# Two transformer layers with attention, gated feed-forward and adapter feed-forward

A Trainium2 kernel in raw Bass, and a series of changes to it. Each change is traced through the code, then its result is given.

The kernel runs two layers over 2048 tokens, each as a chain of phases: projections, attention, output projection and a feed-forward. In `project`, PE fills six `acc` banks, ScalarE, VectorE and GpSimd split the "split" outputs into bf16 `parts`, ScalarE copies the "v" outputs to `vout`, and sync stores the slices to DRAM while counting `stored`. In `attention`, PE makes row scores for the next group and key scores for the present one; VectorE takes row maxima, `turn_max` transposes them into one of three `st_ps` banks, and GpSimd and sync bring them back as extra rows of `qst`. The list `takes` numbers the uses of the `st_ps` banks within a group (the opening `turn_max` comes before them), and `taken` and `used_before` turn that number into counts of `st_made` (PE has written) and `st_used` (ScalarE has read). Within a phase, ordering between engines is by such semaphore counts.

## The inputs

The reference program's inputs, by name, type and shape:

~~~text
L0_attn_x: float32 [2, 1024, 512]
L0_attn_w_q: float32 [512, 512]
L0_attn_w_k: float32 [512, 512]
L0_attn_w_v: float32 [512, 512]
L0_attn_w_o: float32 [512, 512]
L0_ffn_gate_w: int32 [1376, 512]
L0_ffn_gate_s: float32 [1376, 1]
L0_ffn_up_w: int32 [1376, 512]
L0_ffn_up_s: float32 [1376, 1]
L0_ffn_down_w: int32 [512, 1376]
L0_ffn_down_s: float32 [512, 1]
L1_attn_Wqkv: float32 [512, 544]
L1_attn_Wo: float32 [512, 512]
L1_ffn_W: float32 [512, 512]
L1_ffn_b: float32 [512]
L1_ffn_A: float32 [8, 512, 16]
L1_ffn_B: float32 [8, 16, 512]
L1_ffn_p_scores: float32 [8]
~~~

## The kernel

This version passes the check below. Parts that the changes do not touch are left out, as marked.

~~~python
from contextlib import ExitStack
import numpy as np
import concourse.bass as bass
from concourse import mybir
F32 = mybir.dt.float32
F32R = mybir.dt.float32r
BF16 = mybir.dt.bfloat16
I32 = mybir.dt.int32
ALU = mybir.AluOpType
ACT = mybir.ActivationFunctionType
AX = mybir.AxisListType
P = 128
BATCH, SEQ, D = 2, 1024, 512
TOK = BATCH * SEQ
NT = TOK // P
DC = D // P
BLK = 512
NB = TOK // BLK
TB = BLK // P
HEADS, HD = 32, 16
GH = 4
NG = HEADS // GH
ITS = BATCH * NG
HALF = 512
KT = SEQ // P
QT = HALF // P
SCALE = HD ** -0.5
FF = 1376
FT = -(-FF // P)
FLAST = FF - (FT - 1) * P
LN_EPS = 1e-5
ER = 128
CLAMP, NORM_EPS = 0.5, 1e-6
Q_PARTS = (0, 0, 0, 1, 1, 2)
K_PARTS = (0, 1, 2, 0, 1, 0)
MAIN = HD * len(Q_PARTS)
ALIBI = 9
SHIFT = 3
def widths(causal, half):
    out = []
    for kt in range(KT):
        first = kt * P - half * HALF
        if causal and first >= HALF:
            break
        diagonal = causal and first >= 0
        out.append((first if diagonal else 0, diagonal))
    return out
def settle(engine, passed):
    engine.sem_inc(passed, 1)
# ... lines 50 to 71 left out
def load_block(sp, n, x, nb, free=None):
    if nb:
        sp.wait_ge(n.loaded, 16 * nb)
    if free:
        sp.wait_ge(*free)
    sp.dma_start(n.x[:, nb % 2, :, :], x[BLK * nb:BLK * (nb + 1), :].rearrange("(t p) d -> p t d", p=P)
                 ).then_inc(n.loaded, 16)
# ... lines 79 to 142 left out
    def count(self, k):
        return self.order.index(k) + 1
    def parts(self, k, c, cols):
        return self.high[k][:, c, cols], self.low[k][:, c, cols]
class Residual:
    def __init__(self, sb, sems, tag):
# ... lines 149 to 152 left out
        self.summed, self.meaned, self.padded, self.rooted, self.inverted, self.normed, self.added = (
            sems(n) for n in ("y_stats", "y_mean", "y_var_eps", "y_root", "y_rstd", "y_normed", "x_added"))
        self.stored = sems("x_stored")
def residual_vector(dve, r, y, t):
    dve.bn_stats(r.stats[:, :], y).then_inc(r.summed, 1)
# ... lines 158 to 174 left out
def store_block(sp, r, n, out, nb):
    sp.wait_ge(r.added, TB * (nb + 1))
    if nb:
        sp.wait_ge(r.stored, 16 * nb)
    sp.dma_start(out[BLK * nb:BLK * (nb + 1), :].rearrange("(t p) d -> p t d", p=P), n.x[:, nb % 2, :, :]
                 ).then_inc(r.stored, 16)
def project(nc, sb, ps, sems, tag, x, ident, w_aps, outputs, constants=()):
    n_out = len(outputs)
    splits = [u for u, o in enumerate(outputs) if o[0] == "split"]
    vs = [u for u, o in enumerate(outputs) if o[0] == "v"]
    ns, nv = len(splits), len(vs)
    n = Norm(sb, ps, sems, tag)
    parts = sb(f"parts{tag}", [P, ns, 3, BLK], BF16)
    rest = sb(f"rest{tag}", [P, ns, BLK], F32)
    vout = sb(f"vout{tag}", [P, TB, D if nv == TB else outputs[vs[0]][3]], F32)
    w = Weights(sb, sems, tag, w_aps)
    acc = ps(f"acc_ps{tag}", [P, 6, BLK], F32)
    made = sems("product_made")
    passed = sems("pool_passed")
    hi_out, rest_out, mid_out, low_out = (sems(k) for k in (
        "part0_ready", "rest_ready", "part1_ready", "parts_ready"))
    v_out, const_loaded = sems("v_ready"), sems("constants_loaded")
    stored = [sems(f"stored{i}") for i in range(3)]
    assert n_out % 3 == 0
    def stores(u, nb):
        return stored[u % 3], 16 * (nb * (n_out // 3) + u // 3 + 1)
    def bank_free(u, nb, first):
        if u < 6 and first:
            return None
        q, b = (u - 6, nb) if u >= 6 else (n_out + u - 6, nb - 1)
        return (rest_out, b * ns + splits.index(q) + 1) if q in splits else (v_out, b * nv + vs.index(q) + 1)
    with nc.Block() as block:
        @block.sync
        def _(sp):
            for dst, src in constants:
                sp.dma_start(dst, src).then_inc(const_loaded, 16)
            load_block(sp, n, x, 0)
            w.load(sp)
            load_block(sp, n, x, 1)
            def store(nb, first):
                for u, o in enumerate(outputs):
                    if u in splits:
                        s = splits.index(u)
                        sp.wait_ge(low_out, nb * ns + s + 1)
                        src = parts[o[3]:o[3] + o[4], s, :, :]
                    else:
                        s = vs.index(u)
                        sp.wait_ge(v_out, nb * nv + s + 1)
                        src = vout[:, :, :] if o[4] else vout[:, s, :].rearrange("p (g c) -> p g c", g=NG)
                    if not (first and u < 3):
                        sp.wait_ge(*(stores(u - 3, nb) if u >= 3 else stores(n_out + u - 3, nb - 1)))
                    sp.dma_start(o[-1](nb, s), src).then_inc(stored[u % 3], 16)
            for nb in range(NB):
                if nb + 2 < NB:
                    load_block(sp, n, x, nb + 2, (n.normed, TB * (nb + 1)))
                store(nb, nb == 0)
            for u in range(n_out - 3, n_out):
                sp.wait_ge(*stores(u, NB - 1))
        @block.vector
        def _(dve):
            def rests(nb, which):
                for s in which:
                    u = splits[s]
                    o = outputs[u]
                    rows = slice(o[3], o[3] + o[4])
                    dve.wait_ge(hi_out, nb * ns + s + 1)
                    if nb:
                        dve.wait_ge(low_out, (nb - 1) * ns + s + 1)
                    dve.scalar_tensor_tensor(out=rest[rows, s, :], in0=acc[rows, u % 6, :], scalar=o[5],
                                             in1=parts[rows, s, 0, :], op0=ALU.mult, op1=ALU.subtract
                                             ).then_inc(rest_out, 1)
            norm_vector(dve, n, 0)
            w.split_low(dve, w.order[:1])
            norm_low(dve, n, 0)
            w.split_low(dve, w.order[1:])
            for nb in range(NB):
                if nb < NB - 1:
                    norm_vector(dve, n, nb + 1)
                rests(nb, range(0, 4))
                if nb < NB - 1:
                    norm_low(dve, n, nb + 1)
                rests(nb, range(4, ns))
        @block.gpsimd
        def _(pool):
            with pool.Fori(0, NB) as nb:
                for s, u in enumerate(splits):
                    o = outputs[u]
                    rows = slice(o[3], o[3] + o[4])
                    if o[4] < P:
                        pool.wait_ge(low_out, nb * ns + s)
                    pool.wait_ge(rest_out, nb * ns + s + 1)
                    settle(pool, passed)
                    pool.tensor_copy(parts[rows, s, 1, :], rest[rows, s, :]).then_inc(mid_out, 1)
                    pool.wait_ge(mid_out, nb * ns + s + 1)
                    pool.tensor_tensor(parts[rows, s, 2, :], rest[rows, s, :], parts[rows, s, 1, :],
                                       ALU.subtract).then_inc(low_out, 1)
                    if o[4] < P:
                        pool.wait_ge(low_out, nb * ns + s + 1)
                        settle(pool, passed)
        @block.scalar
        def _(act):
            def copies(nb, us, first):
                for u in us:
                    o = outputs[u]
                    act.wait_ge(made, nb * n_out + u + 1)
                    if not first:
                        act.wait_ge(*stores(u, nb - 1))
                    if u in splits:
                        rows = slice(o[3], o[3] + o[4])
                        act.activation(parts[rows, splits.index(u), 0, :], acc[rows, u % 6, :], ACT.Copy,
                                       scale=o[5]).then_inc(hi_out, 1)
                    elif o[4]:
                        act.activation(vout[:, :, :], acc[:, u % 6, 0:TB * o[3]].rearrange(
                            "p (t c) -> p t c", t=TB), ACT.Copy).then_inc(v_out, 1)
                    else:
                        act.activation(vout[:, vs.index(u), :], acc[:, u % 6, :], ACT.Copy).then_inc(v_out, 1)
            norm_root(act, n, 0)
            w.split_high(act, w.order[:1])
            norm_high(act, n, 0)
            w.split_high(act, w.order[1:])
            for nb in range(NB):
                if nb < NB - 1:
                    norm_root(act, n, nb + 1)
                copies(nb, range(0, 4), nb == 0)
                if nb < NB - 1:
                    norm_high(act, n, nb + 1)
                copies(nb, range(4, n_out), nb == 0)
        @block.tensor
        def _(pe):
            def products(nb, us, first):
                for u in us:
                    o = outputs[u]
                    if first:
                        pe.wait_ge(w.ready, w.count(o[1]))
                    old = bank_free(u, nb, first)
                    if old:
                        pe.wait_ge(*old)
                    bank = acc[:, u % 6, :]
                    if u in splits:
                        for c in range(DC):
                            ins = split_product(pe, bank, w.parts(o[1], c, slice(o[2], o[2] + P)), n.parts(nb, c),
                                                c == 0, c == DC - 1)
                    else:
                        for k, t in enumerate(range(TB) if o[4] else [vs.index(u)]):
                            for c in range(DC):
                                ins = split_product(pe, bank[:, k * o[3]:(k + 1) * o[3]],
                                                    n.parts(nb, c, slice(t * P, (t + 1) * P)),
                                                    w.parts(o[1], c, slice(o[2], o[2] + o[3])),
                                                    c == 0, c == DC - 1)
                    ins.then_inc(made, 1)
            if constants:
                pe.wait_ge(const_loaded, 16 * len(constants))
            norm_turn(pe, n, ident, 0)
            for nb in range(NB):
                pe.wait_ge(n.ready, TB * (nb + 1))
                products(nb, range(0, 4), nb == 0)
                if nb < NB - 1:
                    norm_turn(pe, n, ident, nb + 1)
                products(nb, range(4, n_out), nb == 0)
def attention(nc, sb, ps, sems, tag, causal, qparts, kparts, vrows, ot, ident, ident_bf, mask_q, mask_k, fixed_k, bias_q):
    bias_rows = ALIBI if causal else 0
    top = MAIN + bias_rows
    rows = top + SHIFT
    kh = 1 if causal else GH
    qst = sb(f"q_stack{tag}", [rows, 3, 2, GH, HALF], BF16)
    kst = sb(f"k_stack{tag}", [rows, 3, kh, SEQ], BF16)
# ... lines 341 to 350 left out
    o_ps = ps(f"o_ps{tag}", [P, HALF], F32)
    stacks, v_in, v_set, fixed = sems("stacks_loaded"), sems("v_loaded"), sems("v_spread"), sems("fixed_rows")
    scored, maxed = sems("row_scores_ready"), sems("row_max_ready")
    st_made, st_used = sems("key_scores_ready"), sems("key_scores_used")
    m_neg, m_part0, m_rest, m_part1, m_parts, m_rows = (sems(n) for n in (
        "max_negated", "max_part0", "max_rest", "max_part1", "max_parts_ready", "max_rows_ready"))
    pv_done, o_out = sems("probs_used"), sems("o_copied")
    passed, sp_passed = sems("pool_passed"), sems("sp_passed")
    steps = [(half, kt, *w) for half in range(2) for kt, w in enumerate(widths(causal, half))]
    n_steps = len(steps)
    first_of = [next(i for i, s in enumerate(steps) if s[0] == half) for half in range(2)]
    row_units = [[(half, qt, h) for qt in range(QT) for h in range(GH)] for half in range(2)]
    units_at = [[] for _ in steps]
    for half in range(2):
        mine = [i for i, s in enumerate(steps) if s[0] == half]
        mine = mine[:-1] if causal and half else mine
        for n, unit in enumerate(row_units[half]):
            units_at[mine[n * len(mine) // len(row_units[half])]].append((half * GH * QT + n, *unit))
    turn_at = [f + (0 if causal else 1) for f in first_of]
    takes = []
    for i, s in enumerate(steps):
        takes += [("exp", i, h) for h in range(GH)]
        if i == turn_at[s[0]]:
            takes.append(("max", s[0], 0))
    where = {t: n for n, t in enumerate(takes)}
    n_takes = len(takes)
    def is_last(it, k=1):
        return isinstance(it, int) and it >= ITS - k
    def bank_of(n):
        return n % 3
    skipped = where[("max", 1, 0)]
    def taken(it, n):
        return 1 + n_takes * it + n + 1 - (1 if is_last(it) and n >= skipped else 0)
    def used_before(it, n):
        m = max(x for x in range(-n_takes, n) if bank_of(x % n_takes) == bank_of(n)
                and not (is_last(it) and x == skipped))
        if m < 0:
            return max(1 + n_takes * it + m + 1, 1) if isinstance(it, int) else 1 + n_takes * it + m + 1
        return taken(it, m)
    def max_take(n):
        group, half = n
        if half == 1:
            return taken(group, where[("max", 0, 0)])
        if isinstance(group, int) and group == 0:
            return 1
        return taken(group - 1, where[("max", 1, 0)])
    ring = 4
    n_loads = 16 * (3 * len(Q_PARTS) + (2 if causal else 0))
    loop = range(1, ITS - 3)
    assert len(loop) % 3 == 0 and n_steps % ring == 0
    def run(engine, body):
        body(0, 0, False)
        with engine.Fori(0, len(loop) // 3) as i:
            for r in range(3):
                body(3 * i + 1 + r, (1 + r) % 3, True)
        for it in range(ITS - 3, ITS):
            body(it, it % 3, True)
    def key_width(half, qt):
        return (half * QT + qt + 1) * P if causal else SEQ
    with nc.Block() as block:
        @block.sync
        def _(sp):
            def load_stacks(it, buf):
                for r, (a, b) in enumerate(zip(Q_PARTS, K_PARTS)):
                    dst = slice(HD * r, HD * r + HD)
                    for half in range(2):
                        sp.dma_start(qst[dst, buf, half, :, :], qparts(a, it, half)).then_inc(stacks, 16)
                    sp.dma_start(kst[dst, buf, :, :], kparts(b, it)).then_inc(stacks, 16)
                if causal:
                    for half in range(2):
                        sp.dma_start(qst[MAIN:top, buf, half, :, :], bias_q(it, half)).then_inc(stacks, 16)
            def load_v(it):
                sp.dma_start(vload[:, :, :, :].rearrange("p k h d -> p k (h d)"), vrows(it)).then_inc(v_in, 16)
            def max_rows(n, half, buf):
                sp.wait_ge(m_parts, n + 1)
                for p in range(SHIFT):
                    sp.dma_start(qst[top + p:top + p + 1, buf, half, :, :].rearrange(
                        "r h (q c) -> r (h q) c", c=P), mparts[:, p, :]).then_inc(m_rows, 16)
            def body(it, buf, before):
                if before:
                    sp.wait_ge(st_made, 1 + n_takes * it)
                max_rows(2 * it + 1, 1, buf)
                if not is_last(it, 2):
                    sp.wait_ge(stacks, n_loads * (it + 2))
                    settle(sp, sp_passed)
                    load_stacks(it + 2, (buf + 2) % 3)
                if not is_last(it):
                    sp.wait_ge(v_set, it + 2)
                    settle(sp, sp_passed)
                    load_v(it + 1)
                if not is_last(it):
                    max_rows(2 * it + 2, 0, (buf + 1) % 3)
            for buf in range(3):
                for h in range(kh):
                    sp.dma_start(kst[MAIN:rows, buf, h, :], fixed_k[ALIBI - bias_rows:, :]).then_inc(fixed, 16)
            load_stacks(0, 0)
            load_v(0)
            sp.wait_ge(stacks, n_loads)
            load_stacks(1, 1)
            max_rows(0, 0, 0)
            run(sp, body)
            sp.wait_ge(m_rows, 16 * SHIFT * 2 * ITS)
        @block.gpsimd
        def _(pool):
            def spread(it, before):
                pool.wait_ge(v_in, 16 * (it + 1))
# ... lines 457 to 460 left out
            def split_max(n, turned, before):
# ... lines 462 to 475 left out
                pool.tensor_tensor(mparts[:, 2, :], mrest[:, :], mparts[:, 1, :], ALU.subtract).then_inc(m_parts, 1)
            def body(it, before, last):
                spread(it, before)
                split_max(2 * it + 1, (it, 1), True)
                if not last:
                    split_max(2 * it + 2, (it + 1, 0), True)
            pool.memset(vone[:, :, :, :], 1.0).then_inc(v_set, 1)
            pool.wait_ge(v_set, 1)
            split_max(0, (0, 0), False)
            body(0, False, False)
            with pool.Fori(1, ITS - 1) as it:
                body(it, True, False)
            body(ITS - 1, True, True)
        @block.scalar
        def _(act):
            def body(it, before, last):
                for n, (kind, i, h) in enumerate(takes):
                    if kind == "max" and last and i == 1:
                        continue
                    act.wait_ge(st_made, taken(it, n))
                    if kind == "max":
                        act.wait_ge(m_neg, 2 * it + 1 + i)
                        act.activation(mrow[:, :], st_ps[0:GH * QT, bank_of(n), 0:P],
                                       ACT.Copy).then_inc(st_used, 1)
                        continue
                    first = steps[i][2]
                    if h == 0 and (before or i >= ring):
                        act.wait_ge(pv_done, n_steps * it + i - ring + 1)
                    act.activation(probs[:, (i % ring) * GH + h, first:HALF], st_ps[:, bank_of(n), first:HALF],
                                   ACT.Exp).then_inc(st_used, 1)
            act.wait_ge(st_made, 1)
            act.activation(mrow[:, :], st_ps[0:GH * QT, 2, 0:P], ACT.Copy).then_inc(st_used, 1)
            body(0, False, False)
            with act.Fori(1, ITS - 1) as it:
                body(it, True, False)
            body(ITS - 1, True, True)
        @block.vector
        def _(dve):
            def maximum(group, n, half, qt, h):
                dve.wait_ge(scored, 2 * GH * QT * group + n + 1)
                dve.reduce_max(maxes[:, half, h * QT + qt:h * QT + qt + 1],
                               s_ps[:, n % 2, 0:key_width(half, qt)], AX.X).then_inc(maxed, 1)
            def copy_o(it, half):
                dve.wait_ge(pv_done, n_steps * it + (first_of[1] if half == 0 else n_steps))
                dve.tensor_copy(ot(it, half), o_ps[:, :]).then_inc(o_out, 1)
            def body(it, before, last):
                for i in range(n_steps):
                    for n, half, qt, h in units_at[i] if not last else ():
                        if n == half * GH * QT:
                            dve.wait_ge(st_made, max_take((it, half)))
                        maximum(it + 1, n, half, qt, h)
                    if i == 0 and before:
                        copy_o(it - 1, 1)
                    if i == first_of[1]:
                        copy_o(it, 0)
            for half in range(2):
                for n, (_, qt, h) in enumerate(row_units[half]):
                    maximum(0, half * GH * QT + n, half, qt, h)
            body(0, False, False)
            with dve.Fori(1, ITS - 1) as it:
                body(it, True, False)
            body(ITS - 1, True, True)
            copy_o(ITS - 1, 1)
        @block.tensor
        def _(pe):
            def row_scores(group, buf, n, half, qt, h):
                if not (isinstance(group, int) and group == 0 and n < 2):
                    pe.wait_ge(maxed, 2 * GH * QT * group + n - 1)
                q = qst[0:top, buf, half, h, qt * P:(qt + 1) * P]
                width = key_width(half, qt)
                for a in range(0, width, HALF):
                    b = min(a + HALF, width)
                    masked = causal and b == width
                    ins = pe.matmul(s_ps[:, n % 2, a:b], q, kst[0:top, buf, h % kh, a:b],
                                    start=True, stop=not masked)
                    if masked:
                        ins = pe.matmul(s_ps[:, n % 2, width - P:width], ident_bf[:, :], mask_q[:, :],
                                        start=False, stop=True)
                ins.then_inc(scored, 1)
            def turn_max(group, half, bank):
                pe.wait_ge(maxed, 2 * GH * QT * group + (half + 1) * GH * QT)
                pe.matmul(st_ps[0:GH * QT, bank, 0:P], maxes[:, half, :], ident[:, :],
                          start=True, stop=True).then_inc(st_made, 1)
            def values(it, i):
                half, kt, first, _ = steps[i]
                if i == 0:
                    pe.wait_ge(v_set, it + 2)
                if kt == 0 and not (isinstance(it, int) and it == 0 and half == 0):
                    pe.wait_ge(o_out, 2 * it + half)
                last = i == n_steps - 1 or steps[i + 1][0] != half
                pe.wait_ge(st_used, taken(it, where[("exp", i, GH - 1)]))
                for h in range(GH):
                    ins = pe.matmul(o_ps[32 * h:32 * h + 32, first:HALF], vone[:, kt, h % kh, :],
                                    probs[:, (i % ring) * GH + h, first:HALF], start=kt == 0, stop=last)
                ins.then_inc(pv_done, 1)
            def body(it, buf, before):
                last = is_last(it)
                if not last:
                    pe.wait_ge(stacks, n_loads * (it + 2))
                for i, (half, kt, first, diagonal) in enumerate(steps):
                    if i == first_of[half]:
                        pe.wait_ge(m_rows, 16 * SHIFT * (2 * it + half + 1))
                    units = [] if last else list(units_at[i])
                    spacing = -(-len(units) // 2)
                    for h in range(GH):
                        n = where[("exp", i, h)]
                        pe.wait_ge(st_used, used_before(it, n))
                        bank = st_ps[:, bank_of(n), :]
                        ins = pe.matmul(bank[:, first:HALF], kst[0:rows, buf, h % kh, kt * P:(kt + 1) * P],
                                        qst[0:rows, buf, half, h, first:HALF], start=True, stop=not diagonal)
                        if diagonal:
                            ins = pe.matmul(bank[:, first:first + P], ident_bf[:, :], mask_k[:, :],
                                            start=False, stop=True)
                        ins.then_inc(st_made, 1)
                        if h % 2:
                            for unit in units[:spacing]:
                                row_scores(it + 1, (buf + 1) % 3, *unit)
                            units = units[spacing:]
                    if i == 0 and before:
                        values(it - 1, n_steps - 1)
                    if i > 0:
                        values(it, i - 1)
                    if i == turn_at[half] and not (last and half == 1):
                        n = where[("max", half, 0)]
                        pe.wait_ge(st_used, used_before(it, n))
                        turn_max(it + half, 1 - half, bank_of(n))
            pe.wait_ge(stacks, n_loads)
            pe.wait_ge(v_set, 1)
            pe.wait_ge(fixed, 16 * 3 * kh)
            for half in range(2):
                for n, (_, qt, h) in enumerate(row_units[half]):
                    row_scores(0, 0, half * GH * QT + n, half, qt, h)
                if half == 0:
                    turn_max(0, 0, 2)
            run(pe, body)
            values(ITS - 1, n_steps - 1)
def output(nc, sb, ps, sems, tag, x, x_out, ident, ot, wo_ap):
    w = Weights(sb, sems, tag, {"wo": wo_ap})
# ... lines 614 to 624 left out
    with nc.Block() as block:
        @block.sync
        def _(sp):
            w.load(sp)
            for nb in range(NB + 1):
                if nb < NB:
                    if nb:
                        sp.wait_ge(x_loaded, 16 * nb)
                    if nb >= 2:
                        sp.wait_ge(r.stored, 16 * (nb - 1))
                    sp.dma_start(xt[:, nb % 2, :, :], x[BLK * nb:BLK * (nb + 1), :].rearrange(
                        "(t p) d -> p t d", p=P)).then_inc(x_loaded, 16)
                if nb:
                    sp.wait_ge(r.added, TB * nb)
                    if nb > 1:
                        sp.wait_ge(r.stored, 16 * (nb - 1))
                    sp.dma_start(x_out[BLK * (nb - 1):BLK * nb, :].rearrange("(t p) d -> p t d", p=P),
                                 xt[:, (nb - 1) % 2, :, :]).then_inc(r.stored, 16)
            sp.wait_ge(r.stored, 16 * NB)
        @block.tensor
        def _(pe):
            def turn(t):
                if t >= 2:
                    pe.wait_ge(scaled, t - 1)
                for g in range(NG):
                    ins = pe.transpose(a_ps[:, t % 2, g, :], ot(t // (SEQ // P), g, t % (SEQ // P)), ident[:, :])
                ins.then_inc(turned, 1)
            turn(0)
            for t in range(NT):
                pe.wait_ge(scaled, t + 1)
                if t >= 2:
                    pe.wait_ge(ready, t - 1)
                for c in range(DC):
                    ins = pe.transpose(b_ps[:, t % 2, c, :], on[:, c * P:(c + 1) * P], ident[:, :])
                ins.then_inc(back, 1)
                if t < NT - 1:
                    turn(t + 1)
                if t == 0:
                    pe.wait_ge(w.ready, 1)
                pe.wait_ge(ready, t + 1)
                if t >= 2:
                    pe.wait_ge(r.normed, t - 1)
                for c in range(DC):
                    ins = split_product(pe, y_ps[:, t % 2, :], (onh[:, c, :], onl[:, c, :]),
                                        w.parts("wo", c, slice(0, D)), c == 0, c == DC - 1)
                ins.then_inc(made, 1)
        @block.vector
        def _(dve):
            def scale(t):
                dve.wait_ge(turned, t + 1)
                sums = a_ps[:, t % 2, :, :].rearrange("p g (h c) -> p (g h) c", h=GH)
                dve.reciprocal(recip[:, :], sums[:, :, HD]).then_inc(inverted, 1)
                dve.wait_ge(inverted, t + 1)
                if t:
                    dve.wait_ge(back, t)
                dve.tensor_tensor(on[:, :].rearrange("p (h c) -> p h c", c=HD), sums[:, :, 0:HD],
                                  recip[:, :].rearrange("p (h a) -> p h a", a=1).broadcast_to([P, HEADS, HD]),
                                  ALU.mult).then_inc(scaled, 1)
            scale(0)
            w.split_low(dve, w.order)
            for t in range(NT):
                dve.wait_ge(high_out, t + 1)
                if t:
                    dve.wait_ge(made, t)
                dve.tensor_tensor(onl[:, :, :], b_ps[:, t % 2, :, :], onh[:, :, :].bitcast(F32),
                                  ALU.subtract).then_inc(ready, 1)
                if t < NT - 1:
                    scale(t + 1)
                if t:
                    residual_vector(dve, r, y_ps[:, (t - 1) % 2, :], t - 1)
            dve.wait_ge(made, NT)
            residual_vector(dve, r, y_ps[:, (NT - 1) % 2, :], NT - 1)
        @block.scalar
        def _(act):
            w.split_high(act, w.order)
            for t in range(NT):
                act.wait_ge(back, t + 1)
                if t:
                    act.wait_ge(made, t)
                act.activation(onh[:, :, :], b_ps[:, t % 2, :, :], ACT.Copy).then_inc(high_out, 1)
                if t:
                    residual_root(act, r, t - 1)
            residual_root(act, r, NT - 1)
        @block.gpsimd
        def _(pool):
            for t in range(NT):
                if t % TB == 0:
                    pool.wait_ge(x_loaded, 16 * (t // TB + 1))
                residual_add(pool, r, xt[:, t // TB % 2, t % TB, :], t)
def gated_ffn(nc, sb, ps, sems, tag, x, x_out, ident, gate_w, gate_s, up_w, up_s, down_w, down_s):
    n, r = Norm(sb, ps, sems, tag, buffers=1), Residual(sb, sems, tag)
    HW = FF // 2
# ... lines 717 to 742 left out
    def landing(i):
        src = pieces[i][0]
        return land[0:src.shape[0], i % 2, 0:src.shape[1]]
    def slots(b):
        return range(n_gate_up + 2 * b, min(n_gate_up + 2 * b + 2, len(pieces)))
    with nc.Block() as block:
        @block.sync
        def _(sp):
            load_block(sp, n, x, 0)
            for i in range(len(pieces)):
                if i >= 2:
                    sp.wait_ge(w_low, i - 1)
                sp.dma_start(landing(i), pieces[i][0]).then_inc(landed[i % 2], 16)
                if i == 4:
                    for dst, src in ((sg, gate_s), (su, up_s), (ds, down_s)):
                        sp.dma_start(dst[:, :], src).then_inc(s_loaded, 16)
            load_block(sp, n, x, 1)
            for nb in range(NB):
                store_block(sp, r, n, x_out, nb)
                if nb + 2 < NB:
                    load_block(sp, n, x, nb + 2, (r.stored, 16 * (nb + 1)))
            sp.wait_ge(r.stored, 16 * NB)
        @block.gpsimd
        def _(pool):
            for t in range(NT):
                residual_add(pool, r, n.x[:, t // TB % 2, t % TB, :], t)
        @block.scalar
        def _(act):
            def high(i):
                act.wait_ge(landed[i % 2], 16 * (i // 2 + 1))
                act.activation(pieces[i][1], landing(i), ACT.Copy).then_inc(w_high, 1)
            norm_root(act, n, 0)
            norm_high(act, n, 0)
            for i in range(n_gate_up):
                high(i)
            act.wait_ge(s_loaded, 16 * 3)
            for nb in range(NB):
                for j, k in enumerate(frows):
                    c = nb * FT + j
                    act.wait_ge(g_made, c + 1)
                    if c:
                        act.wait_ge(h_out, c)
                    act.activation(silu[0:k, :], g_ps[0:k, :], ACT.Silu, scale=sg[0:k, j:j + 1]).then_inc(silu_out, 1)
                    act.wait_ge(h_out, c + 1)
                    if c >= 2:
                        act.wait_ge(y_made, c - 1)
                    act.activation(hh[0:k, c % 2, :], h[0:k, :], ACT.Copy).then_inc(hh_out, 1)
                    for i in slots(j) if nb == 0 else ():
                        high(i)
                if nb < NB - 1:
                    norm_root(act, n, nb + 1)
                    norm_high(act, n, nb + 1)
                for i in range(TB):
                    residual_root(act, r, TB * nb + i)
        @block.vector
        def _(dve):
# ... lines 799 to 812 left out
            for nb in range(NB):
                for j, k in enumerate(frows):
# ... lines 815 to 822 left out
                    dve.tensor_tensor(hl[0:k, c % 2, :], h[0:k, :], hh[0:k, c % 2, :].bitcast(F32),
                                      ALU.subtract).then_inc(hl_out, 1)
                    for i in slots(j) if nb == 0 else ():
                        low(i)
                if nb < NB - 1:
# ... lines 828 to 833 left out
        def _(pe):
            def down(nb, j):
# ... lines 836 to 838 left out
                pe.wait_ge(hl_out, c + 1)
                if nb and j == 0:
                    pe.wait_ge(y_scaled, TB * nb)
                for i in range(TB):
# ... lines 843 to 847 left out
            for nb in range(NB):
                pe.wait_ge(n.ready, TB * (nb + 1))
                for j, k in enumerate(frows):
                    c = nb * FT + j
                    for w, bank, old, made in ((wg, g_ps, silu_out, g_made), (wu, u_ps, h_out, u_made)):
                        if c:
                            pe.wait_ge(old, c)
                        if nb == 0:
                            pe.wait_ge(w_low, n_gate_up // 2 if (j + 1) * P <= HW else n_gate_up)
                        for d in range(DC):
                            cols = slice(j * P, j * P + k)
# ... lines 859 to 866 left out
def adapter_ffn(nc, sb, ps, sems, tag, x, out, ident, w_ap, b_ap, a_ap, bm_ap, p_ap):
# ... lines 868 to 886 left out
    with nc.Block() as block:
        @block.sync
        def _(sp):
            load_block(sp, n, x, 0)
            w.load(sp)
            sp.dma_start(bias[:, :], b_ap).then_inc(c_loaded, 16)
            sp.dma_start(scores[:, :], p_ap).then_inc(c_loaded, 16)
            load_block(sp, n, x, 1)
            for nb in range(NB):
                store_block(sp, r, n, out, nb)
                if nb + 2 < NB:
                    load_block(sp, n, x, nb + 2, (r.stored, 16 * (nb + 1)))
            sp.wait_ge(r.stored, 16 * NB)
        @block.gpsimd
        def _(pool):
            for t in range(NT):
                residual_add(pool, r, n.x[:, t // TB % 2, t % TB, :], t)
        @block.scalar
        def _(act):
# ... lines 906 to 910 left out
            for nb in range(NB):
# ... lines 912 to 919 left out
                for i in range(TB):
# ... lines 921 to 934 left out
                    act.activation(norms[:, par, :], norms[:, par, :], ACT.Sqrt).then_inc(roots, 1)
                    if i == 1 and nb < NB - 1:
                        norm_high(act, n, nb + 1)
                    residual_root(act, r, t)
        @block.vector
        def _(dve):
# ... lines 941 to 945 left out
            for nb in range(NB):
# ... lines 947 to 953 left out
                for i in range(TB):
# ... lines 955 to 957 left out
                    dve.tensor_tensor(z[:, par, :], z_ps[:, par, :], bias[:, :], ALU.add).then_inc(z_out, 1)
                    if i == 1 and nb < NB - 1:
                        norm_low(dve, n, nb + 1)
                    dve.wait_ge(roots, t + 1)
# ... lines 962 to 976 left out
        def _(pe):
            norm_turn(pe, n, ident, 0)
            for nb in range(NB):
                pe.wait_ge(n.ready, TB * (nb + 1))
                if nb:
                    pe.wait_ge(u_scaled, nb)
                else:
                    pe.wait_ge(w.ready, w.count("a"))
                for c in range(DC):
                    ins = split_product(pe, u_ps[:, :], w.parts("a", c, slice(0, ER)), n.parts(nb, c),
                                        c == 0, c == DC - 1)
                ins.then_inc(u_made, 1)
                if nb == 0:
                    pe.wait_ge(w.ready, w.count("bm"))
                for i in range(TB):
                    t = TB * nb + i
                    cols = slice(i * P, (i + 1) * P)
                    if t >= 2:
                        pe.wait_ge(z_out, t - 1)
                    for c in range(DC):
                        ins = split_product(pe, z_ps[:, t % 2, :], n.parts(nb, c, cols),
                                            w.parts("w", c, slice(0, D)), c == 0, c == DC - 1)
                    ins.then_inc(z_made, 1)
                    pe.wait_ge(u_out, nb + 1)
                    if t >= 2:
                        pe.wait_ge(g_steps, 5 * (t - 1))
                    split_product(pe, m_ps[:, t % 2, :], (uh[:, nb % 2, cols], ul[:, nb % 2, cols]),
                                  w.parts("bm", 0, slice(0, D)), True, True).then_inc(m_made, 1)
                    if i == 1 and nb < NB - 1:
                        norm_turn(pe, n, ident, nb + 1)
def build(nc, x, w_q, w_k, w_v, w_o, gate_w, gate_s, up_w, up_s, down_w, down_s, wqkv, wo1, w1, b1, a1, bm1,
          p1, ident_in, ident_bf_in, mask_q_in, mask_k_in, fixed_k, bias_q_in, out, stop=99):
    with ExitStack() as whole:
        xs = [x] + [nc.dram_tensor(f"x{k}", (TOK, D), F32, kind="Internal").ap() for k in range(1, 4)] + [out]
        ident = whole.enter_context(nc.sbuf_tensor("ident", [P, P], F32))
        ident_bf = whole.enter_context(nc.sbuf_tensor("ident_bf", [P, P], BF16))
        mask_q = whole.enter_context(nc.sbuf_tensor("mask_q", [P, P], BF16))
        mask_k = whole.enter_context(nc.sbuf_tensor("mask_k", [P, P], BF16))
        q_parts = [nc.dram_tensor(f"q_parts{l}", (3, ITS, GH * HD, SEQ), BF16, kind="Internal").ap() for l in range(2)]
        k_parts = [nc.dram_tensor("k_parts0", (3, ITS, GH * HD, SEQ), BF16, kind="Internal").ap(),
                   nc.dram_tensor("k_parts1", (3, BATCH, HD, SEQ), BF16, kind="Internal").ap()]
        v_rows = [nc.dram_tensor("v_rows0", (ITS, P, KT, GH * HD), F32, kind="Internal").ap(),
                  nc.dram_tensor("v_rows1", (BATCH, P, KT, HD), F32, kind="Internal").ap()]
        def one(i):
            return slice(i, i + 1) if isinstance(i, int) else bass.ds(i, 1)
        def store_parts(scratch, j):
            def to(nb, s):
# ... lines 1024 to 1037 left out
        def phase():
# ... lines 1039 to 1041 left out
            def sb(name, shape, dt):
                return ctx.enter_context(nc.sbuf_tensor(name, shape, dt))
            def ps(name, shape, dt):
                return ctx.enter_context(nc.psum_tensor(name, shape, dt))
            def sems(name):
                mine.append(nc.alloc_semaphore(f"{name}_{number}"))
                return mine[-1]
            def give_back():
                nc.clear_and_free_semaphores(mine)
                nc.all_engine_barrier()
            ctx.callback(give_back)
# ... lines 1053 to 1063 left out
        for layer in range(2):
# ... lines 1065 to 1072 left out
            with ExitStack() as kept:
                tag = "BG"[layer]
                oT = kept.enter_context(nc.sbuf_tensor(f"oT{tag}", [P, ITS, 2, HALF], F32))
# ... lines 1076 to 1087 left out
                def v_of(it):
                    return v_rows[layer][one(it // NG if layer else it)].rearrange("i p k c -> (i p) k c")
                def bias_q(it, half):
                    return bias_q_in[one(it % NG), :, half].rearrange("i r h t -> (i r) h t")
# ... lines 1092 to 1110 left out
        if stop < 99:
            dump = whole.enter_context(nc.semaphore("dump"))
            with nc.Block() as block:
                @block.sync
                def _(sp):
                    sp.dma_start(out, xs[{2: 1, 3: 2, 6: 3}[stop]]).then_inc(dump, 16)
                    sp.wait_ge(dump, 16)
# ... lines 1118 to 1139 left out
def kernel(**inputs):
# ... lines 1141 to 1143 left out
    def columns(v):
        return np.pad(v.reshape(FF), (0, FT * P - FF)).reshape(FT, P).T
# ... lines 1146 to 1159 left out
    for name, v in arrays.items():
        v = np.ascontiguousarray(v)
        in_map[f"in_{name}"] = v
        args.append(nc.dram_tensor(f"in_{name}", v.shape, mybir.dt.from_np(v.dtype), kind="ExternalInput").ap())
    args.append(nc.dram_tensor("out_0", (TOK, D), F32, kind="ExternalOutput").ap())
# ... lines 1165 to 1168 left out
~~~

## The check

Each version is built for the chip and then run in the instruction-level simulator with its race detector on. The run must end, and the outputs must be finite and agree with the reference within bounds. A version can fail by a data race (a PSUM bank conflict among them), a semaphore race, a deadlock, NaN or inf, wrong values, a read of memory that it has not written, or a refusal by the build. The simulator fills memory that was never written with NaN and refuses most reads of bytes that still belong to an earlier tile.

## Change 1, to the kernel above

~~~diff
--- before.py
+++ after.py
@@ -193,11 +193,7 @@
     passed = sems("pool_passed")
     hi_out, rest_out, mid_out, low_out = (sems(k) for k in (
         "part0_ready", "rest_ready", "part1_ready", "parts_ready"))
-    v_out, const_loaded = sems("v_ready"), sems("constants_loaded")
-    stored = [sems(f"stored{i}") for i in range(3)]
-    assert n_out % 3 == 0
-    def stores(u, nb):
-        return stored[u % 3], 16 * (nb * (n_out // 3) + u // 3 + 1)
+    v_out, stored, const_loaded = sems("v_ready"), sems("stored"), sems("constants_loaded")
     def bank_free(u, nb, first):
         if u < 6 and first:
             return None
@@ -221,15 +217,14 @@
                         s = vs.index(u)
                         sp.wait_ge(v_out, nb * nv + s + 1)
                         src = vout[:, :, :] if o[4] else vout[:, s, :].rearrange("p (g c) -> p g c", g=NG)
-                    if not (first and u < 3):
-                        sp.wait_ge(*(stores(u - 3, nb) if u >= 3 else stores(n_out + u - 3, nb - 1)))
-                    sp.dma_start(o[-1](nb, s), src).then_inc(stored[u % 3], 16)
+                    if not (first and u == 0):
+                        sp.wait_ge(stored, 16 * (nb * n_out + u))
+                    sp.dma_start(o[-1](nb, s), src).then_inc(stored, 16)
             for nb in range(NB):
                 if nb + 2 < NB:
                     load_block(sp, n, x, nb + 2, (n.normed, TB * (nb + 1)))
                 store(nb, nb == 0)
-            for u in range(n_out - 3, n_out):
-                sp.wait_ge(*stores(u, NB - 1))
+            sp.wait_ge(stored, 16 * NB * n_out)
         @block.vector
         def _(dve):
             def rests(nb, which):
@@ -278,7 +273,7 @@
                     o = outputs[u]
                     act.wait_ge(made, nb * n_out + u + 1)
                     if not first:
-                        act.wait_ge(*stores(u, nb - 1))
+                        act.wait_ge(stored, 16 * ((nb - 1) * n_out + u + 1))
                     if u in splits:
                         rows = slice(o[3], o[3] + o[4])
                         act.activation(parts[rows, splits.index(u), 0, :], acc[rows, u % 6, :], ACT.Copy,
@@ -363,14 +358,12 @@
     units_at = [[] for _ in steps]
     for half in range(2):
         mine = [i for i, s in enumerate(steps) if s[0] == half]
-        mine = mine[:-1] if causal and half else mine
         for n, unit in enumerate(row_units[half]):
             units_at[mine[n * len(mine) // len(row_units[half])]].append((half * GH * QT + n, *unit))
-    turn_at = [f + (0 if causal else 1) for f in first_of]
     takes = []
     for i, s in enumerate(steps):
         takes += [("exp", i, h) for h in range(GH)]
-        if i == turn_at[s[0]]:
+        if i == first_of[s[0]] + 1:
             takes.append(("max", s[0], 0))
     where = {t: n for n, t in enumerate(takes)}
     n_takes = len(takes)
@@ -429,7 +422,6 @@
             def body(it, buf, before):
                 if before:
                     sp.wait_ge(st_made, 1 + n_takes * it)
-                max_rows(2 * it + 1, 1, buf)
                 if not is_last(it, 2):
                     sp.wait_ge(stacks, n_loads * (it + 2))
                     settle(sp, sp_passed)
@@ -438,6 +430,7 @@
                     sp.wait_ge(v_set, it + 2)
                     settle(sp, sp_passed)
                     load_v(it + 1)
+                max_rows(2 * it + 1, 1, buf)
                 if not is_last(it):
                     max_rows(2 * it + 2, 0, (buf + 1) % 3)
             for buf in range(3):
@@ -595,7 +588,7 @@
                         values(it - 1, n_steps - 1)
                     if i > 0:
                         values(it, i - 1)
-                    if i == turn_at[half] and not (last and half == 1):
+                    if i == first_of[half] + 1 and not (last and half == 1):
                         n = where[("max", half, 0)]
                         pe.wait_ge(st_used, used_before(it, n))
                         turn_max(it + half, 1 - half, bank_of(n))
~~~

One `stored` semaphore replaces three, `units_at` includes the last causal step, the max turn is fixed at `first_of + 1`, and `max_rows(2 * it + 1, 1, buf)` follows the loads. Two things are to be checked: whether each `stored` count awaited by act proves that the source slice's own store has landed, and whether PE issues `turn_max` at the position `takes` gives it for `used_before` and `taken`.

Store k = `nb * n_out + u` is issued behind `sp.wait_ge(stored, 16 * (nb * n_out + u))`, a count of 16k, and store 0 needs none. The Trainium skill's page "DMA: Bandwidth & Descriptors" says that transfers in flight on one semaphore can fill each other's counts. Here only one transfer on `stored` is in flight, so increments 16k + 1 to 16(k + 1) are all its own. Act awaits `16 * ((nb - 1) * n_out + u + 1)`, the full count of the previous store of the slice it overwrites.

In causal attention the max entries stand at 8 and 25 of `takes`, and PE turns at steps 1 and 5. `used_before(0, n)` gives 7 and 24, for tiles 5 and 22, both issued already. `taken(0, n)` gives 10 and 27, exactly the `st_made` increments those turns make. Without `causal` the entries are 8 and 41, at steps 1 and 9.

PE and DVE read one `units_at`, now two units per causal second-half step. The moved `max_rows` feeds PE's wait at step 4 or 8, while PE itself needs the same `stacks` and `v_set` counts by step 1. From group 1 on, the stack loads that now go first are still held by `sp.wait_ge(st_made, 1 + n_takes * it)`. Every wait is met.

Verdict: it passes the check.

Result: the version passed the check.

## Change 2, to the kernel above

~~~diff
--- before.py
+++ after.py
@@ -429,7 +429,6 @@
             def body(it, buf, before):
                 if before:
                     sp.wait_ge(st_made, 1 + n_takes * it)
-                max_rows(2 * it + 1, 1, buf)
                 if not is_last(it, 2):
                     sp.wait_ge(stacks, n_loads * (it + 2))
                     settle(sp, sp_passed)
@@ -438,6 +437,7 @@
                     sp.wait_ge(v_set, it + 2)
                     settle(sp, sp_passed)
                     load_v(it + 1)
+                max_rows(2 * it + 1, 1, buf)
                 if not is_last(it):
                     max_rows(2 * it + 2, 0, (buf + 1) % 3)
             for buf in range(3):
@@ -545,10 +545,10 @@
                 width = key_width(half, qt)
                 for a in range(0, width, HALF):
                     b = min(a + HALF, width)
-                    masked = causal and b == width
+                    diagonal = causal and b == width
                     ins = pe.matmul(s_ps[:, n % 2, a:b], q, kst[0:top, buf, h % kh, a:b],
-                                    start=True, stop=not masked)
-                    if masked:
+                                    start=True, stop=not diagonal)
+                    if diagonal:
                         ins = pe.matmul(s_ps[:, n % 2, width - P:width], ident_bf[:, :], mask_q[:, :],
                                         start=False, stop=True)
                 ins.then_inc(scored, 1)
@@ -557,7 +557,7 @@
                 pe.matmul(st_ps[0:GH * QT, bank, 0:P], maxes[:, half, :], ident[:, :],
                           start=True, stop=True).then_inc(st_made, 1)
             def values(it, i):
-                half, kt, first, _ = steps[i]
+                half, kt, first, diagonal = steps[i]
                 if i == 0:
                     pe.wait_ge(v_set, it + 2)
                 if kt == 0 and not (isinstance(it, int) and it == 0 and half == 0):
~~~

Sync's `max_rows(2 * it + 1, 1, buf)` moves behind the stack and V loads, and locals in `row_scores` and `values` are named `diagonal`. Two things are to be checked: whether the `stacks` and `v_set` waits now ahead of `max_rows` can be met before PE needs that `m_rows` count, and whether the `diagonal` that PE's `body` reads for `mask_k` still comes from its own `steps` entry.

PE's `body` waits for `m_rows` twice: at step 0 for `16 * SHIFT * (2 * it + 1)` and at `first_of[1]`, step 4 or 8, for 48 more. The last 48 of the first count come from `max_rows` issued before `run` or at the end of sync's previous `body`. Only the second wait needs this group's moved call. The counts now ahead of it are `n_loads * (it + 2)` on `stacks` and `it + 2` on `v_set`. PE itself passes the first at the top of its `body` and the second in `values(it, 0)`, called at step 1, so both are reached before PE needs the moved rows. Pool also calls `spread` before `split_max(2 * it + 1, (it, 1), True)`, the order sync now follows. The two `max_rows` keep their order, and the lines that stood between them waited on `stacks` and `v_set`, never on `m_rows`. The stack loads now go out ahead of the `m_parts` wait, but from group 1 on `sp.wait_ge(st_made, 1 + n_takes * it)` still stands before them, so PE has finished the key scores of group `it - 1`, whose buffer they fill.

`row_scores`, `values` and `body` are separate Python functions, and each assigns its own `diagonal`. In `body` it is bound by `for i, (half, kt, first, diagonal) in enumerate(steps):`, and calling `row_scores` inside the `h` loop leaves that binding alone. The `mask_k` matmul and its `stop` flag are unchanged.

Verdict: it passes the check.

Result: the version passed the check.

## Change 3, to the kernel above

~~~diff
--- before.py
+++ after.py
@@ -370,7 +370,7 @@
     takes = []
     for i, s in enumerate(steps):
         takes += [("exp", i, h) for h in range(GH)]
-        if i == turn_at[s[0]]:
+        if i == first_of[s[0]] + 1:
             takes.append(("max", s[0], 0))
     where = {t: n for n, t in enumerate(takes)}
     n_takes = len(takes)
~~~

The "max" entry is put into `takes` after step `first_of + 1` of each half, whether or not the attention is causal, while PE's `turn_at` test is unchanged. Two things are to be checked: whether the `st_used` count from `used_before` is reachable when PE arrives at `turn_max`, and whether the `st_made` count and `st_ps` bank ScalarE uses for `mrow` belong to that `turn_max`.

For causal attention `first_of` and `turn_at` are both `[0, 4]`. The new test makes `takes` run step 0 at 0 to 3, step 1 at 4 to 7 and the max at 8. PE still calls `turn_max` at step 0, behind `pe.wait_ge(st_used, used_before(it, n))` with n = 8. Index 5 is the previous user of bank 2, so the count is `taken(0, 5)` = 7, for a tile of step 1.

At that point `st_made` is 1 + 4 = 5. ScalarE has copied the opening `mrow` and done four `Exp`, so `st_used` is 5. Its next entry, index 4, waits for `st_made` 6, which only PE can give, and PE waits for 7. DVE stands behind them at `scored` 37, as unit 4 of group 1 belongs to step 1; sync waits for `m_parts` 2.

The `mrow` copy would wait for `taken(0, 8)` = 10 and read bank 2, whereas this `turn_max` would make increment 6, which ScalarE assigns to index 4 in bank 1. That second fault lies behind the unreachable 7, so the deadlock comes first.

Verdict: it deadlocks.

Result: the version deadlocked.

~~~text
DeadlockException: Deadlock detected!
simulate(): machine quiescent with 21 timeline(s) still parked — deadlock:
  core 0 I-10763: parked on SemWait { wait: SyncWait { sync_type: semaphore, id: 112, ant_name: Some("max_parts_ready_6"), wait_mode: sem_ge_imm, wait_value: Some(2), wait_reg: None }, receive_overhead_ns: 0 }
  core 0 I-11177: parked on SemWait { wait: SyncWait { sync_type: semaphore, id: 107, ant_name: Some("key_scores_used_6"), wait_mode: sem_ge_imm, wait_value: Some(10), wait_reg: None }, receive_overhead_ns: 8 }
  core 0 I-11298: parked on SemWait { wait: SyncWait { sync_type: semaphore, id: 106, ant_name: Some("key_scores_ready_6"), wait_mode: sem_ge_imm, wait_value: Some(6), wait_reg: None }, receive_overhead_ns: 8 }
[cut]
~~~

## Change 4, on top of change 1

~~~diff
--- before.py
+++ after.py
@@ -358,8 +358,10 @@
     units_at = [[] for _ in steps]
     for half in range(2):
         mine = [i for i, s in enumerate(steps) if s[0] == half]
+        mine = mine[:-1] if causal and half else mine
         for n, unit in enumerate(row_units[half]):
             units_at[mine[n * len(mine) // len(row_units[half])]].append((half * GH * QT + n, *unit))
+    turn_at = [f + (0 if causal else 1) for f in first_of]
     takes = []
     for i, s in enumerate(steps):
         takes += [("exp", i, h) for h in range(GH)]
~~~

The causal second half again leaves its last step out when row units are assigned to `units_at`, and a `turn_at` list is defined again. Two things are to be checked: whether PE and DVE still walk the redistributed units in one order that `scored`, `maxed` and `max_take` can satisfy, and whether `takes` and PE's `turn_max` test place the max at the same step in both attention kinds.

In the causal second half `mine` is now steps 4 to 10, and `n * len(mine) // len(row_units[half])` deals the 16 units out as 3, 2, 2, 3, 2, 2, 2. PE and DVE both walk `units_at[i]` in ascending n. With three units `spacing` is 2, so PE issues two after h = 1 and one after h = 3, dropping none. `row_scores` waits for `maxed` up to unit n - 2, which DVE has been given already. DVE's first second-half unit, at step 4, waits for `max_take((it, 1))`, which is 50 * `it` + 10; PE makes that turn at step 1. Its first unit of step 0 waits for the turn of step 5 in the group before, or in group 0 for the opening turn.

In the version it starts from, `takes` tests `if i == first_of[s[0]] + 1:` and PE tests `if i == first_of[half] + 1`. Causal entries 8 and 25 match turns at steps 1 and 5; the others, 8 and 41, match steps 1 and 9. Both tests read `first_of`, so the list `turn_at`, `[0, 4]` for causal, moves neither. As `takes` is unchanged, `used_before` gives every bank the same `st_used` count as before.

Verdict: it passes the check.

Result: the version passed the check.
